# A change to a kernel

A Trainium2 kernel in raw Bass. Each change is traced through the code before it is run; then its result is given, and at the end why.

## The kernel

This version passes the check below. Parts that the changes do not touch are left out, as marked.

~~~python
from contextlib import ExitStack
import concourse.bass as bass
from concourse import mybir
F32 = mybir.dt.float32
BF16 = mybir.dt.bfloat16
I32 = mybir.dt.int32
ALU = mybir.AluOpType
ACT = mybir.ActivationFunctionType
AX = mybir.AxisListType
P = 128
B, F, D = 2048, 33, 128
TILE = P
TILES = B // TILE
Q = 4
QCOLS = P // Q
STEPS = QCOLS
# ... lines 17 to 23 stand in the diff
FM = F - 1
PAIRS = F * SHIFTS
HALF = PAIRS // 2
STEP_COLS = Q * PAIRS
BANK = 512
UNITS = P // Q
PAIRED = 2
HALVES = 2
WAVES = PAIRED * HALVES
HIGH_STEPS = 3 * R // 2
ROWS = P // 2
PER_ROWS = Q // 2
SLOTS = 2 * PAIRED
SUM_BEHIND = 2
RING = 3
# ... lines 39 to 52 stand in the diff
    order = []
    for blk in range(BLOCKS):
        order += [(1, blk, c) for c in range(L1)]
# ... lines 56 to 59 left out
TOWER = tower_order()
MIXES_AFTER = {(1, 0, 3): 1, (2, 0, 0): 1,
               (2, 1, 0): 2, (2, 1, 1): 2, (1, 2, 3): 1, (3, 1, 0): 1, (2, 2, 0): 2}
assert sum(MIXES_AFTER.values()) == MIX_BEHIND
def late_mixes(n):
    first = ALL_CHUNKS - MIX_BEHIND + sum(MIXES_AFTER.get(bank, 0) for bank in TOWER[:n])
# ... lines 66 to 69 left out
def high_slot(k, j):
    return R // 2 * k + j if j < R // 2 else R // 2 + j
def positive(engine, semaphore, count):
# ... lines 73 to 90 stand in the diff
        def psum(name, shape, dt=F32):
            return ctx.enter_context(nc.psum_tensor(name, shape, dt))
        def sem(name):
            return ctx.enter_context(nc.semaphore(name))
# ... lines 95 to 115 stand in the diff
        low = sb("low", [P, SLOTS, PAIRS])
        high = sb("high", [P, HIGH_STEPS, PAIRED, PAIRS])
        sign_col = [sb(f"sign_col{i}", [P, R, PAIRED, QCOLS]) for i in range(2)]
# ... lines 119 to 124 left out
        folded = sb("folded", [P, FM, FM])
        w_rows = sb("w_rows", [P, 2, R * CHUNKS, ROWS])
        mixed = [sb(f"mixed{i}", [P, Q, R, FM]) for i in range(2)]
# ... lines 128 to 175 stand in the diff
        hidden_ready = sem("hidden_ready")
# ... lines 177 to 183 stand in the diff
        exp_ready = sem("exp_ready")
        fold_step = sem("fold_step")
        folded_ready = sem("folded_ready")
        w_stored = sem("w_stored")
        w_loaded = sem("w_loaded")
        mix_ready = sem("mix_ready")
        mix_copied = sem("mix_copied")
        mix_scaled = sem("mix_scaled")
# ... lines 192 to 196 left out
        def by_row(banks, first):
            return banks[:, first:first + 2, :].rearrange("p h (a x) -> p (h a) x", a=PER_ROWS)[:, :, 0:R * FM]
        def by_pair(banks, bank, r):
            return banks[:, bank, :].rearrange("p (a x) -> p a x", a=PER_ROWS)[:, :, FM * r:FM * (r + 1)]
        def late_home(u):
# ... lines 202 to 310 stand in the diff
                             y_rows[UNITS * q:UNITS * q + 1].rearrange("one (k b) -> one k b", b=P)
                             ).then_inc(y_stored, 16)
# ... lines 313 to 346 stand in the diff
                    at = bass.ds(PAIRED * s + pair, 1)
                    if half == 0:
                        act.wait_ge(sum_ready, PAIRED * s + pair + 1)
# ... lines 350 to 353 left out
                    act.wait_ge(raw_ready, WAVES * (s + R) + w + 1)
                    into = high[:, high_slot(k, j), pair] if half else low[:, PAIRED * (j % 2) + pair]
                    act.activation(
                        into.rearrange("p (c n) -> p c n", c=2), raw[:, at_ring:at_ring + 2, 0:HALF], ACT.Relu,
                        bias=g_shift[:, at] if half else bias[:, HALVES * pair:HALVES * pair + 1],
                        scale=g_size[:, at] if half else 1.0).then_inc(hidden_ready, 1)
            def copy_mix(u, k):
                act.wait_ge(ao_ready, u + 1)
                act.wait_ge(mix_ready, u + 3)
                act.activation(mixed[k][:].rearrange("p q r f -> p q (r f)"), by_row(raw, 2 * MIX_SLOT), ACT.Copy
                               ).then_inc(mix_copied, 1)
            def exp(t):
                positive(act, folded_ready, t)
                act.wait_ge(max_ready, t + 1)
                act.activation(skew_write[:, 1:SHIFTS + 1, :].rearrange("p (h s) i -> p h s i", h=2),
                               scores[:, :, 0:HALF].rearrange("p h (s i) -> p h s i", i=F), ACT.Exp,
                               bias=neg_max[:, 0:1], accum_out=row_sum[:, 0:1]).then_inc(exp_ready, 1)
# ... lines 371 to 418 stand in the diff
            exp(TILES - 1)
            for n, (layer, blk, c) in enumerate(TOWER):
                bank = raw[:, n % 4, :]
                if layer == 1:
                    act.wait_ge(l1_summed, L1 * blk + c + 1)
                    act.activation(h1[:, c, :], h1[:, c, :], ACT.Relu).then_inc(tower_taken, 1)
                elif layer == 2:
                    act.wait_ge(tower_ready, n + 1)
                    act.activation(h2[:, c, :], bank, ACT.Relu, bias=b2_sb[:, c:c + 1]).then_inc(tower_taken, 1)
# ... lines 428 to 432 left out
        def _(dve):
            dve.sem_inc(ao_ready, 2)
            dve.sem_inc(sum_ready, SLOTS)
            dve.memset(onehot[:], 0.0).then_inc(onehot_made, 1)
# ... lines 437 to 453 stand in the diff
            dve.wait_ge(g_step, 1)
            dve.tensor_scalar(sign, sign, -1.0, None, ALU.add).then_inc(g_step, 1)
            dve.wait_ge(g_step, 2)
            dve.tensor_tensor(size, of_high, sign, ALU.mult).then_inc(g_step, 1)
            dve.tensor_tensor(to_low, of_low, sign, ALU.mult).then_inc(g_step, 1)
            dve.wait_ge(g_step, 3)
# ... lines 460 to 472 stand in the diff
                at, step_q = row.offset, FX
                left = bass.AP(row.tensor, at, [row.ap[0], [step_q, Q], [0, SHIFTS], [1, F]])
                right = bass.AP(row.tensor, at + 1, [row.ap[0], [step_q, Q], [1, SHIFTS], [1, F]])
# ... lines 476 to 485 left out
            def add_halves(s, k, j):
                for pair in range(PAIRED):
                    upper = high[:, high_slot(k, j), pair]
                    dve.wait_ge(hidden_ready, RING + WAVES * s + HALVES * (pair + 1))
# ... lines 490 to 527 left out
            def two_chunks(t, parity, c, mixes, softmax=False):
                for k in range(2):
                    n = CHUNKS * t + c + k
                    dve.wait_ge(kept, n + 1)
                    for j in range(R):
                        m = R * (c + k) + j
                        multiply(STEPS * t + m, m, parity, j)
                        if j == 0:
                            place_signs(n, c + k, k)
                        if softmax and k == 1 and j == 0:
                            find_max(t - 1)
                        if type(t) is not int or t > 0 or type(c) is not int or m >= SUM_BEHIND:
                            add_halves(STEPS * t + m - SUM_BEHIND, k if j >= SUM_BEHIND else 1 - k, (j - SUM_BEHIND) % R)
                        if softmax and k == 1 and j == 1:
                            fold(t - 1)
                        if mixes and j == 3:
                            if type(c) is int and c == 0:
# ... lines 545 to 557 stand in the diff
                add_halves(s, 1, s % R)
# ... lines 559 to 565 stand in the diff
                                      ALU.add).then_inc(l1_summed, 1)
                if n == L1 - 1:
                    fold(TILES - 1)
                for u in late_mixes(n):
                    finish_mix(u, u // CHUNKS, u // CHUNKS % 2, u % CHUNKS, u % 2, bank=late_home(u))
        @block.tensor
        def _(pe):
# ... lines 573 to 595 stand in the diff
                            rows, dims = slice(ROWS * h, ROWS * (h + 1)), slice(d, d + D // 2)
                            last = pe.matmul(by_pair(bank[0], bank[1] + h, r)[dims], x_mix[k][rows, r, dims],
                                             w_rows[rows, parity, CHUNKS * r + c, :], start=True, stop=True)
                last.then_inc(mix_ready, 1)
            def hide(s, j, after_mix=None, after_turn=None):
                pe.wait_ge(products_ready, s + 1)
                for w in range(WAVES):
                    at_ring = 2 * wave_slot(j, w)
                    if j == GUESTS_AT and w == 0:
                        evicted(s - 1, WAVES - 1)
                    elif j == GUESTS_AT and w == 1:
                        if after_mix is not None:
                            pe.wait_ge(mix_copied, after_mix + 1)
                    elif j == GUESTS_AT and w == 2:
                        if after_turn is not None:
                            pe.wait_ge(kept, after_turn + 1)
                    else:
                        pe.wait_ge(hidden_ready, WAVES * s + w + 1)
                    for c in range(2):
                        for q in range(Q):
                            at = q * PAIRS + c * HALF
                            last = pe.matmul(raw[UNITS * q:UNITS * (q + 1), at_ring + c, 0:HALF],
                                             attn_wt[:, UNITS * w:UNITS * (w + 1)],
                                             products[j][:, at:at + HALF], start=True, stop=True)
                    last.then_inc(raw_ready, 1)
            def score(n, k, first=False):
                pe.wait_ge(sign_ready, n + 1)
                pe.wait_ge(sum_ready, SLOTS + PAIRED * R * (n + 1))
                for h in range(2):
                    for pair in range(PAIRED):
                        for j in range(R):
                            last = pe.matmul(scores[QCOLS * j:QCOLS * (j + 1), h, 0:HALF], sign_col[k][:, j, pair],
# ... lines 628 to 702 stand in the diff
                positive(pe, tower_taken, n - 3)
                if layer == 1:
                    if c == 0:
                        pe.wait_ge(ao_ready, 2 + (blk + 1) * ALL_CHUNKS // BLOCKS)
                    last = pe.matmul(bank, w1_mid[:, c * P:(c + 1) * P], ao[:, cols], start=True, stop=True)
                elif layer == 2:
                    pe.wait_ge(tower_taken, TOWER.index((1, blk, L1 - 1)) + 1)
                    for j in range(L1):
                        last = pe.matmul(bank, w2_sb[:, j, c * P:(c + 1) * P], h1[:, j, :],
                                         start=(j == 0), stop=(j == L1 - 1))
                else:
                    pe.wait_ge(w3_spread, 1)
                    pe.wait_ge(tower_taken, TOWER.index((2, blk, L2 - 1)) + 1)
                    for j in range(L2):
                        for q in range(Q):
                            last = pe.matmul(bank[UNITS * q:UNITS * (q + 1), 0:P], w3_wide[:, j, :],
                                             h2[:, j, P * q:P * (q + 1)], start=(j == 0), stop=(j == L2 - 1))
                last.then_inc(tower_ready, 1)
                for u in late_mixes(n):
# ... lines 722 to 742 stand in the diff
~~~

## The check

Each version is built for the chip and then run in the instruction-level simulator with its race detector on. The run must end, and the outputs must be finite and agree with the reference within bounds. A version can fail by a data race, a semaphore race, a deadlock, NaN or inf, wrong values, a read of memory that it has not written, or a refusal by the build. The simulator fills memory that was never written with NaN and refuses most reads of bytes that still belong to an earlier tile.

## Change 1, to the kernel above

~~~diff
--- before.py
+++ after.py
@@ -17,7 +17,8 @@
 R = 4
 CHUNKS = STEPS // R
 ALL_CHUNKS = TILES * CHUNKS
-TURN_AHEAD = CHUNKS // 2
+TURN_AHEAD = 2
+TURNS_HELD = 4
 MIX_BEHIND = CHUNKS + 2
 SHIFTS = (F - 1) // 2
 FX = F + SHIFTS
@@ -39,14 +40,16 @@
 GUESTS_AT = R // 2
 MIX_SLOT = GUESTS_AT * WAVES % RING
 TURN_SLOT = (GUESTS_AT * WAVES + 1) % RING
+SPARE_SLOT = (GUESTS_AT * WAVES + 2) % RING
 assert (R * WAVES + 2) % RING == 0
-PARTS = [(0, 14), (14, 28), (28, 32), (32, 33)]
 H1, H2 = 512, 256
 BLOCK = 512
 BLOCKS = B // BLOCK
 L1, L2 = H1 // P, H2 // P
-FIELD_GROUPS = [(part, f, min(f + Q, hi)) for part, (lo, hi) in enumerate(PARTS) for f in range(lo, hi, Q)]
-WEIGHTS = 10
+LAST_ROWS = TILE // 2
+LAST_COL = R * FM
+IDS = ALL_CHUNKS * R
+SHARES_FIRST = 10
 assert 2 * HALF == PAIRS and HALF <= BANK and WAVES * UNITS == P
 assert R * FM == P and Q * P == BANK
 def tower_order():
@@ -73,18 +76,19 @@
     if type(count) is not int or count > 0:
         engine.wait_ge(semaphore, count)
 def all_tiles(nc, engine, tile):
-    tile(0, 0, mixes=(False, False), turns=(False, True))
+    tile(0, 0, mixes=(False, False))
     tile(1, 1, mixes=(False, True))
     with nc.Fori(2, TILES - 3, 2, engines=[engine.engine], hint_back_edge=True) as t:
         tile(t, 0)
         tile(t + 1, 1)
     tile(TILES - 2, 0)
-    tile(TILES - 1, 1, turns=(True, False))
-def build(nc, gnn, ids, tables, w1, b1, w2, b2, w3, attn_w, attn_b, y):
-    x_dram = nc.dram_tensor("x_scratch", (TILES, TILE, FM, D), F32, kind="Internal").ap()
-    x_last_dram = nc.dram_tensor("x_last_scratch", (TILES, TILE, D), F32, kind="Internal").ap()
+    tile(TILES - 1, 1, turn_on=False)
+def last_half(v):
+    return v // (CHUNKS // 2) % 2 if v % (CHUNKS // 2) == 0 else None
+def build(nc, ids, table, gnn_t, gnn_spread, attn_wt_in, w1, w2, small, y):
+    x_dram = nc.dram_tensor("x_scratch", (ALL_CHUNKS, P, R, D), F32, kind="Internal").ap()
     w_dram = nc.dram_tensor("weights_scratch", (TILES, TILE, FM, FM), F32, kind="Internal").ap()
-    l1_dram = nc.dram_tensor("layer1_scratch", (P, BLOCKS * L1 * BLOCK), F32, kind="Internal").ap()
+    l1_dram = nc.dram_tensor("layer1_scratch", (P, (BLOCKS - 1) * L1 * BLOCK), F32, kind="Internal").ap()
     with ExitStack() as ctx:
         def sb(name, shape, dt=F32):
             return ctx.enter_context(nc.sbuf_tensor(name, shape, dt))
@@ -95,21 +99,18 @@
         ident = sb("ident", [P, P])
         onehot = sb("onehot", [P, 2 * QCOLS])
         attn_wt = sb("attn_wt", [P, P])
-        bias = sb("bias", [P, WAVES])
+        small_sb = sb("small_sb", [P, WAVES + L1 + 2 * L2])
         w1_mid = sb("w1_mid", [P, H1])
         w2_sb = sb("w2_sb", [P, H1 // P, H2])
-        w3_sb = sb("w3_sb", [P, H2 // P])
         w3_wide = sb("w3_wide", [P, H2 // P, UNITS])
-        b1_sb = sb("b1_sb", [P, H1 // P])
-        b2_sb = sb("b2_sb", [P, H2 // P])
         g_sign = sb("g_sign", [P, B // 2])
         g_low = sb("g_low", [P, B // 2])
         g_size = sb("g_size", [P, B // 2])
         g_shift = sb("g_shift", [P, B // 2])
-        ids_sb = sb("ids_sb", [P, F], I32)
-        x_b = sb("x_b", [P, F, D])
-        x_turn = [sb(f"x_turn{i}", [P, R, D]) for i in range(2)]
-        x_turn_last = [sb(f"x_turn_last{i}", [ROWS, D]) for i in range(2)]
+        ids_sb = sb("ids_sb", [P, IDS + TILES + 2], I32)
+        x_turn = sb("x_turn", [P, TURNS_HELD, R, D])
+        x_last = sb("x_last", [P, D])
+        l1_first = sb("l1_first", [P, L1 * BLOCK])
         x_mix = [sb(f"x_mix{i}", [P, R, D]) for i in range(2)]
         xt = sb("xt", [P, 2, TILE, FX])
         products = [sb(f"products{i}", [P, STEP_COLS]) for i in range(R)]
@@ -128,48 +129,45 @@
         ao = sb("ao", [P, B])
         low_flat = low[:].rearrange("p s n -> p (s n)")
         high_flat = high[:].rearrange("p s j n -> p (s j n)")
-        g_rows = high_flat[:, 0:B].rearrange("p (t a) -> p t a", a=D)
+        bias = small_sb[:, 0:WAVES]
+        b1_sb = small_sb[:, WAVES:WAVES + L1]
+        b2_sb = small_sb[:, WAVES + L1:WAVES + L1 + L2]
+        w3_sb = small_sb[:, WAVES + L1 + L2:WAVES + L1 + 2 * L2]
+        spread = high_flat[:, 0:B].rearrange("p (w s) -> p w s", w=WAVES)
         gt = high_flat[:, B:2 * B]
-        attn_w_rows = high_flat[:, 2 * B:2 * B + D]
-        w1_gnn = high_flat[:, 2 * B + D:2 * B + D + H1]
-        w1_ends = high_flat[:, 2 * B + D + H1:2 * B + D + 3 * H1].rearrange("p (c n) -> p c n", n=H1)
+        w1_gnn = high_flat[:, 2 * B:2 * B + H1]
+        w1_ends = high_flat[:, 2 * B + H1:2 * B + 3 * H1].rearrange("p (c n) -> p c n", n=H1)
         y_rows = low_flat[:, 0:B // Q]
         h1 = products[1][:, 0:L1 * BLOCK].rearrange("p (c n) -> p c n", n=BLOCK)
         h2 = products[0][:, 0:L2 * BLOCK].rearrange("p (c n) -> p c n", n=BLOCK)
-        staged = [xt[:, 1].rearrange("p b f -> p (b f)"), ao[:]]
-        STAGED = 3 * L1 * BLOCK
-        x_b_flat = x_b[:].rearrange("p f d -> p (f d)")
-        l1_gnn = [x_b_flat[:, 0:L1 * BLOCK], x_b_flat[:, L1 * BLOCK:2 * L1 * BLOCK],
+        staged = xt[:, 1].rearrange("p b f -> p (b f)")
+        l1_gnn = [l1_first[:], x_turn[:].rearrange("p k r d -> p (k r d)"),
                   high_flat[:, 0:L1 * BLOCK], high_flat[:, L1 * BLOCK:2 * L1 * BLOCK]]
         raw = psum("raw", [P, 2 * RING, BANK])
         scores = psum("scores", [P, 2, BANK])
         constants = sem("constants")
         skewed_zeroed = sem("skewed_zeroed")
         w_rows_zeroed = sem("w_rows_zeroed")
-        start_in = sem("start_in")
-        weights_in = sem("weights_in")
+        wt_in = sem("wt_in")
+        w1_ends_in = sem("w1_ends_in")
+        gt_in = [sem(f"gt_in{i}") for i in range(BLOCKS)]
+        spread_in = sem("spread_in")
+        small_in = sem("small_in")
+        tower_in = sem("tower_in")
         onehot_made = sem("onehot_made")
-        start_turned = sem("start_turned")
-        start_kept = sem("start_kept")
         w1_added = sem("w1_added")
         w3_spread = sem("w3_spread")
         l1_product = sem("l1_product")
         l1_kept = sem("l1_kept")
         l1_stored = sem("l1_stored")
         l1_loaded = [sem(f"l1_loaded{i}") for i in range(BLOCKS)]
-        fields_turned = sem("fields_turned")
-        fields_kept = sem("fields_kept")
         ids_in = sem("ids_in")
-        part_free = sem("part_free")
-        gathered = [sem(f"gathered{i}") for i in range(len(PARTS))]
-        x_stored = [sem(f"x_stored{i}") for i in range(len(PARTS))]
-        turn_loaded = [sem(f"turn_loaded{i}") for i in range(2)]
+        ids_ready = sem("ids_ready")
+        turn_loaded = [sem(f"turn_loaded{i}") for i in range(TURNS_HELD)]
+        last_loaded = sem("last_loaded")
+        x_stored = [sem(f"x_stored{i}") for i in range(TURNS_HELD)]
         mix_loaded = [sem(f"mix_loaded{i}") for i in range(2)]
-        mix_loads = sem("mix_loads")
         turned = sem("turned")
-        turns_begun = sem("turns_begun")
-        mixes_begun = sem("mixes_begun")
-        last_zeroed = sem("last_zeroed")
         kept = sem("kept")
         products_ready = sem("products_ready")
         raw_ready = sem("raw_ready")
@@ -177,7 +175,6 @@
         sum_ready = sem("sum_ready")
         sign_ready = sem("sign_ready")
         scored = sem("scored")
-        g_spread = sem("g_spread")
         g_step = sem("g_step")
         max_found = sem("max_found")
         max_ready = sem("max_ready")
@@ -202,109 +199,69 @@
             return (scores, 0) if u % 2 else (raw, 4)
         skew_write = skewed[:, 0:F * (FX + 1)].rearrange("p (i w) -> p w i", w=FX + 1)
         skew_read = skewed[:, 0:F * FX].rearrange("p (i w) -> p i w", w=FX)
-        START = 1 + TILES
         G_STEPS = 6
         ONEHOTS = 1 + Q
         block = ctx.enter_context(nc.Block())
         @block.sync
         def _(sp):
-            def next_ids(t):
-                sp.dma_start(ids_sb[:], ids[bass.ds(t * TILE, TILE), :]).then_inc(ids_in, 16)
-            def store_x(t):
-                for part, (lo, hi) in enumerate(PARTS):
-                    sp.wait_ge(gathered[part], 16 * (hi - lo) * (t + 1))
-                    if hi <= FM:
-                        sp.dma_start(x_dram[bass.ds(t, 1), :, lo:hi, :].rearrange("one b f d -> (one b) f d"),
-                                     x_b[:, lo:hi, :]).then_inc(x_stored[part], 16)
-                    else:
-                        sp.dma_start(x_last_dram[bass.ds(t, 1)].rearrange("one b d -> (one b) d"),
-                                     x_b[:, FM, :]).then_inc(x_stored[part], 16)
-            def chunk_rows(t, c):
-                return x_dram[bass.ds(t, 1)].rearrange(
-                    "one (c r q) f d -> (one c) (q f) r d", q=Q, r=R)[bass.ds(c, 1)].rearrange(
-                    "one p r d -> (one p) r d")
-            def load_turn(v, t, c, k):
-                sp.wait_ge(turned, v - 1)
-                sp.dma_start(x_turn[k][:], chunk_rows(t, c)).then_inc(turn_loaded[k], 16)
-                sp.dma_start(x_turn_last[k][0:Q * R], x_last_dram[bass.ds(t, 1)].rearrange(
-                    "one (c b) d -> (one c) b d", b=Q * R)[bass.ds(c, 1)].rearrange("one b d -> (one b) d")
-                    ).then_inc(turn_loaded[k], 16)
-            def load_mix(u, t, c, k):
+            def store_x(v):
+                k = v % TURNS_HELD
+                sp.wait_ge(turn_loaded[k], 16 * R * (v // TURNS_HELD + 1))
+                sp.dma_start(x_dram[v], x_turn[:, k]).then_inc(x_stored[k], 16)
+            def load_mix(u):
                 sp.wait_ge(mix_ready, u + 1)
-                sp.sem_inc(mix_loads, 1)
-                sp.dma_start(x_mix[k][:], chunk_rows(t, c)).then_inc(mix_loaded[k], 16)
+                sp.wait_ge(x_stored[u % TURNS_HELD], 16 * (u // TURNS_HELD + 1))
+                sp.dma_start(x_mix[u % 2][:], x_dram[u]).then_inc(mix_loaded[u % 2], 16)
             def turn_weights(t, parity):
                 sp.wait_ge(folded_ready, t + 1)
                 sp.dma_start(w_dram[bass.ds(t, 1)].rearrange("one b i k -> (one b) (i k)"),
                              folded[:].rearrange("p i k -> p (i k)")).then_inc(w_stored, 16)
                 sp.wait_ge(w_stored, 16 * (t + 1))
-                positive(sp, mix_ready, 2 + CHUNKS * max(t - 1, 0) if type(t) is int else 2 + CHUNKS * (t - 1))
+                sp.wait_ge(mix_ready, 2 + CHUNKS * max(t - 1, 0))
                 for q in range(Q):
                     at = FM * (q % PER_ROWS)
                     sp.dma_start(w_rows[FM * q:FM * (q + 1), parity, :, at:at + FM],
                                  w_dram[bass.ds(t, 1)].rearrange("one (rc q) i k -> q i (one rc) k", q=Q)[q]
                                  ).then_inc(w_loaded, 16)
-            sp.dma_start(ids_sb[:], ids[0:TILE, :]).then_inc(ids_in, 16)
-            sp.dma_start(attn_w_rows, attn_w).then_inc(start_in, 16)
-            sp.dma_start(g_rows, gnn.rearrange("(t p) a -> p t a", p=P)).then_inc(start_in, 16)
-            with nc.allow_non_contiguous_dma(reason="a column of 32 biases for each quarter of the units"):
-                for q in range(Q):
-                    sp.dma_start(bias[UNITS * q:UNITS * (q + 1)], attn_b.rearrange("(w u) -> u w", u=UNITS)
-                                 ).then_inc(weights_in, 16)
-            sp.dma_start(w1_ends, w1.rearrange("(c p) n -> p c n", p=P)[:, 0:3:2]).then_inc(weights_in, 16)
-            sp.dma_start(w1_mid[:], w1[P:2 * P]).then_inc(weights_in, 16)
-            sp.dma_start(w2_sb[:], w2.rearrange("(c p) n -> p c n", p=P)).then_inc(weights_in, 16)
-            with nc.allow_non_contiguous_dma(reason="biases and w3, one column per 128 values"):
-                sp.dma_start(w3_sb[:], w3.rearrange("(c p) one -> p (c one)", p=P)).then_inc(weights_in, 16)
-                sp.dma_start(b1_sb[:], b1.rearrange("(c p) -> p c", p=P)).then_inc(weights_in, 16)
-                sp.dma_start(b2_sb[:], b2.rearrange("(c p) -> p c", p=P)).then_inc(weights_in, 16)
-            store_x(0)
-            next_ids(1)
-            sp.wait_ge(last_zeroed, 2)
+            sp.dma_start(ids_sb[:], ids).then_inc(ids_in, 16)
+            sp.dma_start(w1_ends, w1.rearrange("(c p) n -> p c n", p=P)[:, 0:3:2]).then_inc(w1_ends_in, 16)
+            sp.dma_start(gt[:, 0:BLOCK], gnn_t[:, 0:BLOCK]).then_inc(gt_in[0], 16)
+            sp.dma_start(small_sb[:], small).then_inc(small_in, 16)
+            sp.dma_start(attn_wt[:], attn_wt_in).then_inc(wt_in, 16)
+            sp.dma_start(gt[:, BLOCK:2 * BLOCK], gnn_t[:, BLOCK:2 * BLOCK]).then_inc(gt_in[1], 16)
+            sp.dma_start(spread, gnn_spread).then_inc(spread_in, 16)
+            for blk in range(2, BLOCKS):
+                cols = slice(BLOCK * blk, BLOCK * (blk + 1))
+                sp.dma_start(gt[:, cols], gnn_t[:, cols]).then_inc(gt_in[blk], 16)
+            for v in range(TURNS_HELD):
+                store_x(v)
+            sp.dma_start(w1_mid[:], w1[P:2 * P]).then_inc(tower_in, 16)
+            sp.dma_start(w2_sb[:], w2.rearrange("(c p) n -> p c n", p=P)).then_inc(tower_in, 16)
             sp.wait_ge(l1_kept, BLOCKS * L1)
-            sp.dma_start(l1_dram[:, 0:STAGED], staged[0][:, 0:STAGED]).then_inc(l1_stored, 16)
-            sp.dma_start(l1_dram[:, STAGED:], staged[1]).then_inc(l1_stored, 16)
+            sp.dma_start(l1_dram, staged[:, 0:(BLOCKS - 1) * L1 * BLOCK]).then_inc(l1_stored, 16)
             def load_l1(blk):
-                sp.dma_start(l1_gnn[blk], l1_dram[:, L1 * BLOCK * blk:L1 * BLOCK * (blk + 1)]
+                sp.dma_start(l1_gnn[blk], l1_dram[:, L1 * BLOCK * (blk - 1):L1 * BLOCK * blk]
                              ).then_inc(l1_loaded[blk], 16)
-            def tile(t, parity, mixes=(True, True), turns=(True, True)):
-                if turns[1]:
-                    store_x(t + 1)
-                    if type(t) is not int or t + 2 < TILES:
-                        next_ids(t + 2)
-                else:
-                    for part in range(len(PARTS)):
-                        sp.wait_ge(x_stored[part], 16 * TILES)
-                    load_l1(0)
-                    load_l1(1)
-                for k in range(2):
-                    n = CHUNKS * t + k
-                    if turns[0]:
-                        load_turn(n + TURN_AHEAD + 2, t, k + TURN_AHEAD + 2, k)
-                    if mixes[1]:
-                        load_mix(n + 2 - MIX_BEHIND, t - 1, k, k)
-                if type(t) is int and t == 1:
+            for n in range(ALL_CHUNKS):
+                t, c = n // CHUNKS, n % CHUNKS
+                if n + TURNS_HELD < ALL_CHUNKS:
+                    store_x(n + TURNS_HELD)
+                if t > 0:
+                    load_mix(n - CHUNKS)
+                if n == CHUNKS + 1:
                     sp.wait_ge(w_rows_zeroed, 1)
-                    sp.wait_ge(l1_stored, 2 * 16)
-                if type(t) is not int or t > 0:
-                    turn_weights(t - 1, 1 - parity)
-                if turns[1] or mixes[1]:
-                    with sp.Fori(2, CHUNKS - 1, 2) as c:
-                        if turns[1]:
-                            for part in range(len(PARTS)):
-                                sp.wait_ge(x_stored[part], 16 * (t + 2))
-                        for k in range(2):
-                            n = CHUNKS * t + c + k
-                            if turns[1]:
-                                load_turn(n + TURN_AHEAD + 2, t + 1, c + k + 2 + TURN_AHEAD - CHUNKS, k)
-                            if mixes[1]:
-                                load_mix(n + 2 - MIX_BEHIND, t - 1, c + k, k)
-            all_tiles(nc, sp, tile)
+                if t > 0 and c == 1:
+                    turn_weights(t - 1, (t - 1) % 2)
+            sp.wait_ge(l1_stored, 16)
+            sp.wait_ge(turned, ALL_CHUNKS)
+            for k in range(TURNS_HELD):
+                sp.wait_ge(x_stored[k], 16 * ALL_CHUNKS // TURNS_HELD)
+            load_l1(1)
             turn_weights(TILES - 1, 1)
             for blk in range(2, BLOCKS):
                 load_l1(blk)
-            for c in range(CHUNKS):
-                load_mix(CHUNKS * (TILES - 1) + c, TILES - 1, c, c % 2)
+            for u in range(ALL_CHUNKS - CHUNKS, ALL_CHUNKS):
+                load_mix(u)
             sp.wait_ge(tower_taken, len(TOWER))
             for q in range(Q):
                 sp.dma_start(y.rearrange("(k q b) one -> q k (b one)", q=Q, b=P)[q:q + 1],
@@ -313,34 +270,37 @@
             sp.wait_ge(y_stored, 16 * Q)
         @block.gpsimd
         def _(pool):
-            def gather(f, part):
-                pool.indirect_dma_start(x_b[:, f, :], None, tables[f],
-                                        bass.IndirectOffsetOnAxis(ap=ids_sb[:, f:f + 1], axis=0)
-                                        ).then_inc(gathered[part], 16)
+            def gather(out, at):
+                return pool.indirect_dma_start(out, None, table,
+                                               bass.IndirectOffsetOnAxis(ap=ids_sb[:, at:at + 1], axis=0))
+            def gather_chunk(v):
+                k = v % TURNS_HELD
+                if v >= TURNS_HELD:
+                    pool.wait_ge(turned, v - TURNS_HELD + 1)
+                    pool.wait_ge(x_stored[k], 16 * (v // TURNS_HELD))
+                for r in range(R):
+                    gather(x_turn[:, k, r, :], R * v + r).then_inc(turn_loaded[k], 16)
+            def gather_last(t):
+                positive(pool, turned, CHUNKS * t - CHUNKS // 2 + 1)
+                gather(x_last[:], IDS + t).then_inc(last_loaded, 16)
             pool.memset(ident[:], 0.0).then_inc(constants, 1)
             pool.wait_ge(constants, 1)
             pool.affine_select(out=ident[:], in_=ident[:], compare_op=ALU.not_equal, fill=1.0, base=0,
                                pattern=[[-1, P]], channel_multiplier=1).then_inc(constants, 1)
-            pool.wait_ge(ids_in, 16)
-            for part, (lo, hi) in enumerate(PARTS):
-                for f in range(lo, hi):
-                    gather(f, part)
+            pool.wait_ge(ids_ready, 2)
+            gather_chunk(0)
+            gather_last(0)
+            gather_chunk(1)
             pool.memset(skewed[:], 0.0).then_inc(skewed_zeroed, 1)
-            for k in range(2):
-                pool.memset(x_turn_last[k][:], 0.0).then_inc(last_zeroed, 1)
             pool.memset(w_rows[:], 0.0).then_inc(w_rows_zeroed, 1)
-            pool.wait_ge(fields_turned, len(FIELD_GROUPS))
-            with pool.Fori(1, TILES) as t:
-                for part, (lo, hi) in enumerate(PARTS):
-                    pool.wait_ge(x_stored[part], 16 * t)
-                    pool.wait_ge(ids_in, 16 * (t + 1))
-                    pool.sem_inc(part_free, 1)
-                    for f in range(lo, hi):
-                        gather(f, part)
+            pool.wait_ge(ids_ready, 3)
+            for v in range(2, ALL_CHUNKS):
+                if v % CHUNKS == 0:
+                    gather_last(v // CHUNKS)
+                gather_chunk(v)
         @block.scalar
         def _(act):
             act.sem_inc(hidden_ready, RING)
-            act.sem_inc(kept, CHUNKS)
             def relu(s, n, k, j):
                 for w in range(WAVES):
                     pair, half, at_ring = w // HALVES, w % HALVES, 2 * wave_slot(j, w)
@@ -371,48 +331,49 @@
             def chunk_of_xt(parity, c):
                 return xt[:, parity].rearrange("p (c r q) f -> p c q r f", q=Q, r=R)[:, bass.ds(c, 1)].rearrange(
                     "p one q r f -> p (one q) r f")
-            def keep_turned(v, parity, c, again):
+            def keep_turned(v, parity, c, half, again, slot=TURN_SLOT):
                 if again:
                     positive(act, mix_scaled, v - 2 * CHUNKS + 1)
                 act.wait_ge(turned, v + 1)
                 at = chunk_of_xt(parity, c)
-                fields = by_row(raw, 2 * TURN_SLOT).rearrange("p q (r f) -> p q r f", f=FM)
-                last = raw[:, 2 * TURN_SLOT, R * FM:R * FM + Q * R]
+                fields = by_row(raw, 2 * slot).rearrange("p q (r f) -> p q r f", f=FM)
+                if half is not None:
+                    positive(act, mix_scaled, v - 2 * CHUNKS + CHUNKS // 2)
+                    act.activation(xt[:, parity, LAST_ROWS * half:LAST_ROWS * (half + 1), FM],
+                                   raw[:, 2 * slot, LAST_COL:LAST_COL + LAST_ROWS], ACT.Copy)
                 act.activation(at[:, :, :, F:FX], fields[:, :, :, 0:SHIFTS], ACT.Copy)
-                act.activation(at[:, :, :, FM], last.rearrange("p (r q) -> p q r", q=Q), ACT.Copy)
                 act.activation(at[:, :, :, 0:FM], fields, ACT.Copy).then_inc(kept, 1)
-            def two_chunks(t, parity, c, half, mixes, turns, softmax=False):
+            def two_chunks(t, parity, c, mixes, turns, softmax=False):
                 for k in range(2):
                     n = CHUNKS * t + c + k
-                    to = (n + TURN_AHEAD, (parity, 1 - parity)[half], c + k + (TURN_AHEAD, TURN_AHEAD - CHUNKS)[half])
                     for j in range(R):
                         if j == GUESTS_AT:
                             if mixes:
                                 copy_mix(n - MIX_BEHIND, k)
                             if turns:
-                                keep_turned(*to, again=mixes)
+                                ahead = c + k + TURN_AHEAD
+                                keep_turned(n + TURN_AHEAD, parity if ahead < CHUNKS else 1 - parity, ahead % CHUNKS,
+                                            last_half(ahead), again=type(t) is not int or t > 1 or ahead >= CHUNKS)
                         if softmax and k == 1 and j == 0:
                             exp(t - 1)
                         relu(R * n + j, n, k, j)
-            def tile(t, parity, mixes=(True, True), turns=(True, True)):
-                two_chunks(t, parity, 0, 0, mixes[0], turns[0], softmax=type(t) is not int or t > 0)
-                two_chunks(t, parity, 2, 0, mixes[1], turns[0])
+            def tile(t, parity, mixes=(True, True), turn_on=True):
+                two_chunks(t, parity, 0, mixes[0], True, softmax=type(t) is not int or t > 0)
+                for c in range(2, CHUNKS - 2, 2):
+                    two_chunks(t, parity, c, mixes[1], True)
                 if type(t) is int and t == 0:
-                    act.wait_ge(l1_stored, 2 * 16)
-                with act.Fori(TURN_AHEAD, CHUNKS - 1, 2) as c:
-                    two_chunks(t, parity, c, 1, mixes[1], turns[1])
-            act.wait_ge(weights_in, 16 * WEIGHTS)
+                    act.wait_ge(l1_stored, 16)
+                two_chunks(t, parity, CHUNKS - 2, mixes[1], turn_on)
+            act.wait_ge(small_in, 16)
             act.activation(row_sum[:], bias[:, 0:1], ACT.Exp)
-            for g, (part, lo, hi) in enumerate(FIELD_GROUPS):
-                act.wait_ge(fields_turned, g + 1)
-                fields = raw[:, g % 4, 0:TILE * (hi - lo)].rearrange("p (f b) -> p f b", b=TILE)
-                again = max(min(hi, SHIFTS) - lo, 0)
-                if again:
-                    act.activation(xt[:, 0].rearrange("p b f -> p f b")[:, F + lo:F + lo + again],
-                                   fields[:, 0:again], ACT.Copy)
-                act.activation(xt[:, 0].rearrange("p b f -> p f b")[:, lo:hi], fields, ACT.Copy
-                               ).then_inc(fields_kept, 1)
-            act.wait_ge(start_kept, START)
+            for n in range(BLOCKS * L1):
+                if n == SHARES_FIRST:
+                    keep_turned(0, 0, 0, 0, False)
+                act.wait_ge(l1_product, n + 1)
+                home, at = (l1_first, n) if n < L1 else (staged, n - L1)
+                act.activation(home[:, BLOCK * at:BLOCK * (at + 1)], raw[:, 4 + n % 2, 0:BLOCK], ACT.Identity,
+                               bias=b1_sb[:, n % L1:n % L1 + 1]).then_inc(l1_kept, 1)
+            keep_turned(1, 0, 1, None, False, slot=SPARE_SLOT)
             act.wait_ge(g_step, G_STEPS)
             act.wait_ge(skewed_zeroed, 1)
             all_tiles(nc, act, tile)
@@ -437,17 +398,23 @@
             dve.wait_ge(onehot_made, 1)
             for q in range(Q):
                 dve.memset(onehot[UNITS * q:UNITS * (q + 1), QCOLS + q:QCOLS + q + 1], 1.0).then_inc(onehot_made, 1)
-            for n in range(START):
-                dve.wait_ge(start_turned, n + 1)
-                dst = attn_wt[:] if n == 0 else gt[:, (n - 1) * TILE:n * TILE]
-                dve.tensor_copy(dst, raw[:, 4 + n % 2, 0:TILE]).then_inc(start_kept, 1)
-            dve.wait_ge(weights_in, 16 * WEIGHTS)
+            dve.wait_ge(ids_in, 16)
+            first, last = R * 2, ids_sb[:, IDS:IDS + TILES]
+            of_fields, of_last = [ids_sb[:, IDS + TILES + i:IDS + TILES + i + 1] for i in range(2)]
+            def row_numbers(at, offset):
+                return dve.tensor_tensor(at, at, bass.AP(offset.tensor, offset.offset, [offset.ap[0], [0, at.shape[1]]]),
+                                         ALU.add)
+            row_numbers(ids_sb[:, 0:first], of_fields).then_inc(ids_ready, 1)
+            row_numbers(last, of_last).then_inc(ids_ready, 1)
+            row_numbers(ids_sb[:, first:IDS], of_fields).then_inc(ids_ready, 1)
+            dve.wait_ge(w1_ends_in, 16)
             dve.tensor_tensor(w1_gnn, w1_ends[:, 0], w1_ends[:, 1], ALU.add).then_inc(w1_added, 1)
+            dve.wait_ge(small_in, 16)
             dve.wait_ge(onehot_made, ONEHOTS)
-            dve.tensor_copy(w3_wide[:], bass.AP(w3_sb[:].tensor, w3_sb[:].offset,
-                                                [w3_sb[:].ap[0], [1, H2 // P], [0, UNITS]])).then_inc(w3_spread, 1)
-            dve.wait_ge(g_spread, WAVES)
-            of_low, of_high = [raw[:, half:WAVES:HALVES, :] for half in range(HALVES)]
+            dve.tensor_copy(w3_wide[:], bass.AP(w3_sb.tensor, w3_sb.offset,
+                                                [w3_sb.ap[0], [1, H2 // P], [0, UNITS]])).then_inc(w3_spread, 1)
+            dve.wait_ge(spread_in, 16)
+            of_low, of_high = [spread[:, half:WAVES:HALVES, :] for half in range(HALVES)]
             as_pairs = [g[:].rearrange("p (s j) -> p j s", j=PAIRED) for g in (g_sign, g_low, g_size, g_shift)]
             sign, to_low, size, shift = as_pairs
             dve.tensor_scalar(sign, of_high, 0.0, 2.0, ALU.is_ge, ALU.mult).then_inc(g_step, 1)
@@ -460,13 +427,6 @@
             for pair in range(PAIRED):
                 w = HALVES * pair + 1
                 dve.tensor_scalar(shift[:, pair], size[:, pair], bias[:, w:w + 1], None, ALU.mult).then_inc(g_step, 1)
-            for n in range(BLOCKS * L1):
-                dve.wait_ge(l1_product, n + 1)
-                at = n * BLOCK % STAGED
-                dve.tensor_scalar(staged[n * BLOCK // STAGED][:, at:at + BLOCK], raw[:, 4 + n % 2, 0:BLOCK],
-                                  b1_sb[:, n % L1:n % L1 + 1], None, ALU.add).then_inc(l1_kept, 1)
-            dve.wait_ge(start_kept, START)
-            dve.wait_ge(fields_kept, len(FIELD_GROUPS))
             def multiply(s, m, tile_parity, parity):
                 dve.wait_ge(raw_ready, WAVES * (s + 1))
                 row = xt[:, tile_parity, bass.ds(Q * m, 1), 0:F]
@@ -545,13 +505,11 @@
                                 finish_mix(n - MIX_BEHIND, t - 2, parity, c + k + CHUNKS - 2, k)
                             else:
                                 finish_mix(n - MIX_BEHIND, t - 1, 1 - parity, c + k - 2, k)
-            def tile(t, parity, mixes=(True, True), turns=(True, True)):
-                if type(t) is int and t == 1:
-                    dve.wait_ge(l1_stored, 2 * 16)
+            def tile(t, parity, mixes=(True, True), turn_on=True):
                 later = type(t) is not int or t > 0
                 two_chunks(t, parity, 0, mixes[0], softmax=later)
                 two_chunks(t, parity, 2, mixes[1])
-                with dve.Fori(TURN_AHEAD, CHUNKS - 1, 2) as c:
+                with dve.Fori(4, CHUNKS - 1, 2) as c:
                     two_chunks(t, parity, c, mixes[1])
             all_tiles(nc, dve, tile)
             for s in range(STEPS * TILES - SUM_BEHIND, STEPS * TILES):
@@ -559,7 +517,9 @@
             find_max(TILES - 1)
             for n, (layer, blk, c) in enumerate(TOWER):
                 if layer == 1:
-                    if c == 0:
+                    if c == 0 and blk == 0:
+                        dve.wait_ge(l1_kept, L1)
+                    elif c == 0:
                         dve.wait_ge(l1_loaded[blk], 16)
                     dve.wait_ge(tower_ready, n + 1)
                     dve.tensor_tensor(h1[:, c, :], raw[:, n % 4, :], l1_gnn[blk][:, BLOCK * c:BLOCK * (c + 1)],
@@ -573,23 +533,26 @@
             pe.sem_inc(raw_ready, R * WAVES)
             pe.sem_inc(mix_ready, 2)
             pe.sem_inc(scored, 2)
-            pe.sem_inc(turned, CHUNKS)
             def evicted(s, w):
                 pe.wait_ge(hidden_ready, RING + WAVES * s + w + 1)
-            def turn(n, v, pairs, k):
-                pe.wait_ge(turn_loaded[k], 32 * (pairs + 1))
-                evicted(R * n + GUESTS_AT - 1, WAVES - 2)
-                pe.sem_inc(turns_begun, 1)
+            def turn(v, slot=TURN_SLOT):
+                k = v % TURNS_HELD
+                pe.wait_ge(turn_loaded[k], 16 * R * (v // TURNS_HELD + 1))
                 for r in range(R):
                     for h in range(2):
                         rows = slice(ROWS * h, ROWS * (h + 1))
-                        pe.transpose(by_pair(raw, 2 * TURN_SLOT + h, r), x_turn[k][rows, r, :], ident[rows, rows])
-                pe.transpose(raw[:, 2 * TURN_SLOT, R * FM:R * FM + ROWS], x_turn_last[k][:], ident[0:ROWS, 0:ROWS]
-                             ).then_inc(turned, 1)
-            def mix(u, pairs, t, parity, c, k, bank):
+                        last = pe.transpose(by_pair(raw, 2 * slot + h, r), x_turn[rows, k, r, :], ident[rows, rows])
+                half = last_half(v)
+                if half is not None:
+                    pe.wait_ge(last_loaded, 16 * (v // CHUNKS + 1))
+                    rows = slice(LAST_ROWS * half, LAST_ROWS * (half + 1))
+                    last = pe.transpose(raw[:, 2 * slot, LAST_COL:LAST_COL + LAST_ROWS], x_last[rows, :],
+                                        ident[rows, rows])
+                last.then_inc(turned, 1)
+            def mix(u, bank):
+                t, parity, c, k = u // CHUNKS, u // CHUNKS % 2, u % CHUNKS, u % 2
                 pe.wait_ge(w_loaded, 16 * R * (t + 1))
-                pe.wait_ge(mix_loaded[k], 16 * (pairs + 1))
-                pe.sem_inc(mixes_begun, 1)
+                pe.wait_ge(mix_loaded[k], 16 * (u // 2 + 1))
                 for r in range(R):
                     for d in range(0, D, D // 2):
                         for h in range(2):
@@ -628,75 +591,46 @@
                                              high[:, high_slot(k, j), pair, h * HALF:(h + 1) * HALF],
                                              start=first and pair == 0, stop=False, skip_group_check=True)
                 last.then_inc(scored, 1)
-            def two_chunks(t, parity, c, pairs, mixes, turns, head=False):
-                for k in range(2):
-                    n = CHUNKS * t + c + k
-                    u = n - MIX_BEHIND if mixes else None
-                    v = n + TURN_AHEAD if turns else None
-                    hide(R * n, 0)
-                    hide(R * n + 1, 1)
-                    if mixes:
-                        evicted(R * n + GUESTS_AT - 1, WAVES - RING)
-                        if head:
-                            mix(u, pairs - MIX_BEHIND // 2, t - 2, parity, c + k + CHUNKS - 2, k, (raw, 2 * MIX_SLOT))
-                        else:
-                            mix(u, pairs - MIX_BEHIND // 2, t - 1, 1 - parity, c + k - 2, k, (raw, 2 * MIX_SLOT))
-                    if turns:
-                        turn(n, v, pairs + (TURN_AHEAD - CHUNKS) // 2, k)
-                    if head and k == 1:
-                        positive(pe, exp_ready, t)
-                    if not (head and k == 0 and type(t) is int and t == 0):
-                        score(n - 1, 1 - k, first=head and k == 1)
-                    hide(R * n + 2, 2, after_mix=u, after_turn=v)
-                    hide(R * n + 3, 3)
-            def tile(t, parity, mixes=(True, True), turns=(True, True)):
-                pairs = CHUNKS // 2 * t
-                two_chunks(t, parity, 0, pairs, mixes[0], turns[0], head=True)
-                two_chunks(t, parity, 2, pairs + 1, mixes[1], turns[0])
-                for pair in range(TURN_AHEAD // 2, CHUNKS // 2):
-                    two_chunks(t, parity, 2 * pair, pairs + pair, mixes[1], turns[1])
-            pe.wait_ge(constants, 2)
-            pe.wait_ge(start_in, 2 * 16)
-            for n in range(START):
-                if n >= 2:
-                    pe.wait_ge(start_kept, n - 1)
-                pe.transpose(raw[:, 4 + n % 2, 0:TILE],
-                             attn_w_rows if n == 0 else g_rows[:, n - 1, :], ident[:]).then_inc(start_turned, 1)
-            pe.wait_ge(start_kept, START)
-            for w in range(WAVES):
-                for q in range(Q):
-                    last = pe.matmul(raw[UNITS * q:UNITS * (q + 1), w, :], ident[:, UNITS * w:UNITS * (w + 1)],
-                                     gt.rearrange("p (s q) -> p q s", q=Q)[:, q], start=True, stop=True)
-                last.then_inc(g_spread, 1)
-            pe.wait_ge(w1_added, 1)
+            def chunk(n):
+                k = n % 2
+                u = n - MIX_BEHIND if n >= MIX_BEHIND else None
+                v = n + TURN_AHEAD if n + TURN_AHEAD < ALL_CHUNKS else None
+                hide(R * n, 0)
+                hide(R * n + 1, 1)
+                if u is not None:
+                    evicted(R * n + GUESTS_AT - 1, WAVES - RING)
+                    mix(u, (raw, 2 * MIX_SLOT))
+                if v is not None:
+                    evicted(R * n + GUESTS_AT - 1, WAVES - 2)
+                    turn(v)
+                if n % CHUNKS == 1:
+                    positive(pe, exp_ready, n // CHUNKS)
+                if n > 0:
+                    score(n - 1, 1 - k, first=n % CHUNKS == 1)
+                hide(R * n + 2, 2, after_mix=u, after_turn=v)
+                hide(R * n + 3, 3)
             def share_of_g(n):
                 blk, c = n // L1, n % L1
+                if c == 0:
+                    pe.wait_ge(gt_in[blk], 16)
                 positive(pe, l1_kept, n - 1)
                 pe.matmul(raw[:, 4 + n % 2, 0:BLOCK], w1_gnn[:, c * P:(c + 1) * P],
                           gt[:, blk * BLOCK:(blk + 1) * BLOCK], start=True, stop=True).then_inc(l1_product, 1)
-            def turn_fields(these):
-                pe.wait_ge(gathered[these], 16 * (PARTS[these][1] - PARTS[these][0]))
-                for g, (part, lo, hi) in enumerate(FIELD_GROUPS):
-                    if part == these:
-                        positive(pe, fields_kept, g - 3)
-                        for f in range(lo, hi):
-                            last = pe.transpose(raw[:, g % 4, TILE * (f - lo):TILE * (f - lo + 1)], x_b[:, f, :],
-                                                ident[:])
-                        last.then_inc(fields_turned, 1)
+            pe.wait_ge(constants, 2)
+            pe.wait_ge(w1_added, 1)
             for n in range(BLOCKS * L1):
-                if n == BLOCKS * L1 // 2:
-                    pe.wait_ge(g_step, G_STEPS)
-                    turn_fields(0)
+                if n == SHARES_FIRST:
+                    turn(0)
                 share_of_g(n)
-            for part in range(1, len(PARTS)):
-                turn_fields(part)
+            turn(1, SPARE_SLOT)
+            pe.wait_ge(wt_in, 16)
             pe.wait_ge(onehot_made, ONEHOTS)
-            tile(0, 0, mixes=(False, False), turns=(False, True))
-            tile(1, 1, mixes=(False, True))
-            for t in range(2, TILES - 1):
-                tile(t, t % 2)
-            tile(TILES - 1, 1, turns=(True, False))
+            pe.wait_ge(l1_kept, BLOCKS * L1)
+            pe.wait_ge(kept, TURN_AHEAD)
+            for n in range(ALL_CHUNKS):
+                chunk(n)
             score(ALL_CHUNKS - 1, 1)
+            pe.wait_ge(tower_in, 2 * 16)
             for n, (layer, blk, c) in enumerate(TOWER):
                 cols = slice(blk * BLOCK, (blk + 1) * BLOCK)
                 bank = raw[:, n % 4, :]
@@ -722,21 +656,37 @@
                     if u % 2:
                         pe.wait_ge(exp_ready, TILES)
                     pe.wait_ge(mix_scaled, u - 1)
-                    mix(u, u // 2, u // CHUNKS, u // CHUNKS % 2, u % CHUNKS, u % 2, late_home(u))
+                    mix(u, late_home(u))
 def kernel(**inputs):
     import numpy as np
     import concourse.bacc as bacc
     from concourse.bass_utils import run_bass_kernel_spmd
     nc = bacc.Bacc("TRN2", target_bir_lowering=False, num_devices=1)
     arrays = {}
-    def given(name):
-        a = np.ascontiguousarray(inputs[name])
+    def laid_out(name, a):
+        a = np.ascontiguousarray(a)
         arrays[f"in_{name}"] = a
         return nc.dram_tensor(f"in_{name}", a.shape, mybir.dt.from_np(a.dtype), kind="ExternalInput").ap()
-    gnn, ids = given("r_gnn_feature"), given("ids")
-    tables = [given(f"tbl_{f}") for f in range(F)]
-    rest = [given(n) for n in ("W_top1", "b_top1", "W_top2", "b_top2", "W_top3", "L0_rec_attn_W", "L0_rec_attn_b")]
+    def columns(a):
+        return np.asarray(a).reshape(-1, P).T
+    tables = [np.asarray(inputs[f"tbl_{f}"]) for f in range(F)]
+    table = laid_out("tables", np.concatenate(tables))
+    first_row = np.cumsum([0] + [len(a) for a in tables[:-1]])
+    of_partition = np.stack([np.tile(first_row[:FM], Q), np.full(P, first_row[FM])], axis=1)
+    ids = np.asarray(inputs["ids"])
+    ids = laid_out("ids", np.concatenate(
+        [ids[:, :FM].reshape(IDS, Q, FM).transpose(1, 2, 0).reshape(P, IDS), ids[:, FM].reshape(TILES, P).T,
+         of_partition.astype(ids.dtype)], axis=1))
+    gnn_t = np.asarray(inputs["r_gnn_feature"]).T
+    gnn_spread = laid_out("gnn_spread", gnn_t.reshape(WAVES, UNITS, B // Q, Q).transpose(3, 1, 0, 2).reshape(
+        P, WAVES, B // Q))
+    gnn_t = laid_out("gnn_t", gnn_t)
+    attn_wt = laid_out("attn_wt", np.asarray(inputs["L0_rec_attn_W"]).T)
+    w1, w2 = laid_out("W_top1", inputs["W_top1"]), laid_out("W_top2", inputs["W_top2"])
+    small = laid_out("small", np.concatenate(
+        [np.tile(np.asarray(inputs["L0_rec_attn_b"]).reshape(WAVES, UNITS).T, (Q, 1)), columns(inputs["b_top1"]),
+         columns(inputs["b_top2"]), columns(inputs["W_top3"])], axis=1))
     y = nc.dram_tensor("out_y", (B, 1), F32, kind="ExternalOutput").ap()
-    build(nc, gnn, ids, tables, *rest, y)
+    build(nc, ids, table, gnn_t, gnn_spread, attn_wt, w1, w2, small, y)
     result = run_bass_kernel_spmd(nc, [arrays], core_ids=[0])
     return result.results[0]["out_y"]
~~~

### Trace

1. Hunks in order.
- Constants: TURN_AHEAD=2, TURNS_HELD=4, SPARE_SLOT=10%3=1, LAST_ROWS=64, LAST_COL=128, IDS=512, SHARES_FIRST=10.
- `build`: new DRAM layouts; x_dram is per chunk, l1_dram loses block 0.
- SBUF: x_b, x_turn_last and small tiles go; ids_sb [P,530], x_turn [P,4,4,128], x_last, l1_first and small_sb come.
- Views and semaphores: spread, gt and w1 views in `high`; `staged` is xt[:,1]; new *_in, ids_ready, last_loaded and x_stored[4].
- SP: unrolled over 128 chunks. Pool: gathers straight into x_turn and x_last. ACT: takes over the layer-1 shares and the turned chunks.
- DVE: row-number adds, reads of `spread`. PE: turn, mix and chunk rewritten. Host: tables concatenated and inputs laid out.

2. Space. The new tiles are 2120+8192+512+8192+48 bytes. Those removed are 16896+4096+1024 and more, so the total shrinks.

3. Are the gathered rows right? Host ids partition is 32q+f and column j holds sample 4j+q. Chunk v uses columns 4v..4v+3, giving sample 16v+4r+q, which matches `"p (c r q) f -> p c q r f"`. The offset `np.tile(first_row[:FM], Q)` gives first_row[f] on that partition. The last field uses column 512+t. Pool waits ids_ready 2 before columns 0..7 and 512, and waits 3 before the rest. DVE adds the offsets; table sizes are not printed.

4. x_turn ring. Gather v waits turned v-3 (turns 0..v-4) and x_stored[k] >= 16*(v//4).
- v=4: turned 1, x_stored[0] 16.
- v=64: turned 61, x_stored[0] 256.
- v=127: turned 124, x_stored[3] 496.
PE and SP wait for the full 64*(v//4+1). The next gathers for that k start only after both uses, so no partial DMA counts mix. The Trainium skill warns of two DMAs in flight on one semaphore; the four gathers of one chunk are always awaited as a whole group.

5. x_last. gather_last(t) waits turned 8t-3, which includes turn 8t-4, the second half of tile t-1. For t=1 that is 5 and turn 4 is done. PE waits 16*(t+1) at v=8t and v=8t+4. No overwrite is early.

6. kept and turned lose their initial 8. ACT increments kept once per v from 0; DVE waits kept n+1 and hide waits n+3 for v=n+2. For n=0 that is 3, met by keep_turned(2) in chunk 0. At n=126 and 127 v is None, and ACT has turn_on=False for that last pair. The counts agree.

7. Column FM reuse: the half write waits mix_scaled v-12. v=16 gives 4, so chunks 0..3 of tile 0 are scaled, rows 0..63. v=20 gives 8. Chunk n=14 asks for 4 mixes and DVE has finished mix 3 in chunk 13. No cycle.

8. SP order. At n=9: store_x(13), load_mix(1), the zero wait, turn_weights(0). load_mix(1) needs mix_ready 2, already given. turn_weights(0) needs folded_ready 1 from DVE in chunk 9, whose turn(11) needs only gather 11. Chunk 10's mix(0) then gets its weights. At n=121 load_mix(113) needs mix 111, done in chunk 121 with tile 13 weights. The final loads follow turned 128 and the stores, so load_l1(1) into x_turn is safe.

9. Layer-1 shares. Banks alternate 4 and 5, and share n waits l1_kept n-1. turn(0) sits before share 10 on PE, and keep_turned(0) before keep 10 on ACT. Staging takes 12*512=6144 of 6272 columns. ACT waits l1_stored before chunks 6 and 7, the first to write xt[:,1] (v=8). Block 0 is read from l1_first after l1_kept 4.

10. `high` aliasing. Views end at 4096+1536=5632 of 6336. ACT writes high only after g_step 6 and all sixteen l1_product. DVE g steps sum to 1+1+2+2=6. gnn_spread transposed (q,u,w,s) equals the former matmul layout. small has 4+4+2+2=12 columns, as declared.

11. PSUM ring. Slots 0, 1, 2 hold turn, spare and mix. The turn waits for wave 6 (slot 0), the mix for wave 5 (slot 2), and hide(…,2) w=2 waits for kept. turn(1) uses banks 2,3, and PE waits kept 2 before hide(0).

12. Which row tiles write which bank inside turn? The loop writes `by_pair(raw, 2 * slot + h, r)` from `x_turn[rows, k, r, :]`: rows 0..63 go to bank 0 and rows 64..127 to bank 1. mix separates them likewise through `bank[1] + h`. Removed code transposed `x_turn_last[k][:]`, partitions 0..63, into bank 0, keeping that split. Now v=4 gives half=1, and `x_last[rows, :]` with rows 64..127 goes to `raw[:, 2 * slot, LAST_COL:...]`, bank 0. Row tile 64 writes bank 0 just after row tile 0 wrote it (r=3, h=0), on the same partitions.

13. Does anything order those two? Between them stand the r=3, h=1 transpose on row tile 64 and `pe.wait_ge(last_loaded, ...)`, long satisfied by v=4. Neither waits for the row-tile-0 write. The Trainium skill's PSUM page says different row tiles may not access one bank at the same time, that software must order them, and that such writes were measured to raise PSUM_COLLISION. The TensorE page says matmuls complete in issue order, but row tiles still run concurrently. Disjoint columns 96..127 and 352..383 against 128..191 do not help, since the conflict is per bank and quadrant. In half 0 all bank-0 writers are row tile 0, so only v=8t+4 is exposed.

14. Weighing. Semaphores, indices, layouts and lifetimes close. The one open place is the half-1 transpose in the even bank, first at v=4 in chunk 2. The intervening h=1 transpose on the same row tile may separate them in time, but no wait does. The forecast is a PSUM bank conflict between row tiles, with a pass possible if the checker takes PE queue order as enough.

Verdict before the run: it fails with a data race (chance of passing: 47 in 100).

### Result

The version failed with a data race.

~~~text
PsumBankConflict: PSUM bank conflict (core 0): PE WRITE(raw) and the earlier PE WRITE(raw) both use PSUM bank 0, partitions 0-31, and nothing orders them: the earlier instruction is PE instruction #392 and engine PE is only synchronized with PE instructions through #377. PSUM collision: two Tensor Engine matmuls from different row tiles (stationary operands at SBUF partitions 0 and 64, tiling mode 64x128) write the same PSUM bank quadrant (partitions 0-127 and 0-127) without ordering. The PE array runs different row tiles of one tiling mode concurrently; on trn2 this is NRT error 1004 (PSUM_COLLISION) at 4 or more fp32 columns per matmul and silently wrong sums at 1-2 columns.
Prior Instruction I-12276 :  PE Matmult out=[dt.float32@raw_set+96:[[3072, 128], [256, 2], [1, 32]]] in=[dt.float32@ident_set:[[128, 64], [1, 64]], dt.float32@x_turn_set+384:[[2048, 64], [1, 128]]] start_tensor_calc=True stop_tensor_calc=True is_transpose=True tile_size=(64, 128) tile_position=(0, 0) 
Current Instruction I-12279 :  PE Matmult wait:S[last_loaded]>=16 out=[dt.float32@raw_set+128:[[3072, 128], [1, 64]]] in=[dt.float32@ident_set+8256:[[128, 64], [1, 64]], dt.float32@x_last_set+8192:[[128, 64], [1, 128]]] start_tensor_calc=True stop_tensor_calc=True is_transpose=True tile_size=(64, 128) tile_position=(64, 0)  update:S[turned]++1
~~~

## Trying a fix

Steps 12 and 13 found it. #392, `raw`+96 from `x_turn` at tile_position (0, 0), is the r=3, h=0 transpose of turn(4); the current instruction, `raw`+128 from `x_last`+8192 at (64, 0), writes bank 0 too. PE is known only through #377. Half 1 belongs in the odd bank, with its row tile.

~~~diff
--- before.py
+++ after.py
@@ -341,5 +341,5 @@
                     positive(act, mix_scaled, v - 2 * CHUNKS + CHUNKS // 2)
                     act.activation(xt[:, parity, LAST_ROWS * half:LAST_ROWS * (half + 1), FM],
-                                   raw[:, 2 * slot, LAST_COL:LAST_COL + LAST_ROWS], ACT.Copy)
+                                   raw[:, 2 * slot + half, LAST_COL:LAST_COL + LAST_ROWS], ACT.Copy)
                 act.activation(at[:, :, :, F:FX], fields[:, :, :, 0:SHIFTS], ACT.Copy)
                 act.activation(at[:, :, :, 0:FM], fields, ACT.Copy).then_inc(kept, 1)
@@ -547,5 +547,5 @@
                     pe.wait_ge(last_loaded, 16 * (v // CHUNKS + 1))
                     rows = slice(LAST_ROWS * half, LAST_ROWS * (half + 1))
-                    last = pe.transpose(raw[:, 2 * slot, LAST_COL:LAST_COL + LAST_ROWS], x_last[rows, :],
+                    last = pe.transpose(raw[:, 2 * slot + half, LAST_COL:LAST_COL + LAST_ROWS], x_last[rows, :],
                                         ident[rows, rows])
                 last.then_inc(turned, 1)
~~~

Half 0 stays in the even bank with row tile 0, and half 1 joins row tile 64 in the odd bank. There `by_pair` fills columns 0..127 and 256..383, so 128..191 are free. The ACT read moves alike; the slot's existing eviction and `kept` waits cover both banks, and no count or space changes. What remains is a second fault behind the first, since the run stopped as early as turn(4). Chance of passing: 80 in 100.

The patched version passed the check.

The check passes, so the suspicion of a second fault behind the first did not come true. The patch cures the fault: half 1 is written and read in the odd bank, where row tile 64 already writes. It adds no wait and gives up no part of the change. The run covers the simulator only; the patched version was not run on a chip.

## Why change 1 failed

The rule is in the Trainium skill's PSUM page: two row tiles may not write one bank × quadrant at once, software must order them, and disjoint columns do not help. Before the change, `x_turn_last[k][:]` started at partition 0, so its transpose into the even bank used the same row tile as the h=0 transposes there. A chip can be harmed too, when the two transposes overlap in time: the page reports error 1004 measured for such writes at 4 or more fp32 columns per matmul, and these write 32 and 64 columns per run.

The trace in hindsight. The forecast of a data race was right, though at 47 in 100 for passing it was close to even. Steps 12 and 13 decided it and hold: `x_last[rows, :]` at v=4 goes into bank 0, and no wait covers the earlier write. The result settles step 14's doubt: the checker does not take PE queue order as enough across row tiles. Step 11 relies on `wave_slot`, whose definition is not printed, though the ring counts agree with it. The trace named no second fault, and the patched version showed none.

To carry over. When a change adds or moves a transpose or matmul that uses fewer than 128 rows, list for each PSUM bank the start partition of the SBUF operands of every instruction that writes it. Two different row tiles of one tiling mode in one bank and quadrant need a real wait, an explicit drain, separate banks or quadrants, or one row tile for both, even with disjoint columns.
